# A change to a kernel

A Trainium2 kernel in Tile for eight cores. Each change is traced through the code before it is run; then its result is given, and at the end why.

## The inputs

From the reference program:

~~~python
kernel_name = 'mk_prb_d1_jaxref_r8_92d24f'
~~~

The reference program's inputs, by name, type and shape, before any split over the cores:

~~~text
L0_attn_x: bfloat16 [2, 1024, 128]
L0_attn_in_proj_w: bfloat16 [4, 384, 128]
L0_attn_in_proj_b: bfloat16 [4, 384]
L0_attn_out_proj_w: bfloat16 [4, 128, 128]
L0_attn_out_proj_b: bfloat16 [4, 128]
L0_attn_ffn1_w: bfloat16 [4, 512, 128]
L0_attn_ffn1_b: bfloat16 [4, 512]
L0_attn_ffn2_w: bfloat16 [4, 128, 512]
L0_attn_ffn2_b: bfloat16 [4, 128]
L0_attn_ln1_w: bfloat16 [4, 128]
L0_attn_ln1_b: bfloat16 [4, 128]
L0_attn_ln2_w: bfloat16 [4, 128]
L0_attn_ln2_b: bfloat16 [4, 128]
L0_attn_final_w: bfloat16 [128]
L0_attn_final_b: bfloat16 [128]
L0_ffn_router_w: bfloat16 [128, 8]
L0_ffn_router_b: bfloat16 [8]
L0_ffn_w1: bfloat16 [8, 128, 512]
L0_ffn_b1: bfloat16 [8, 512]
L0_ffn_w2: bfloat16 [8, 512, 128]
L0_ffn_b2: bfloat16 [8, 128]
~~~

## The kernel

This version passes the check below. Lines that stand in the diff are not repeated here, as marked.

~~~python
import math
import concourse.bass as bass
import concourse.tile as tile
from concourse import mybir
BF = mybir.dt.bfloat16
F32 = mybir.dt.float32
I32 = mybir.dt.int32
U32 = mybir.dt.uint32
ALU = mybir.AluOpType
ACT = mybir.ActivationFunctionType
# ... lines 11 to 16 stand in the diff
SLOTS = [(0,), (1,), (2,), (3,), (4,), (5, 6, 7)]
EXPERTS = {0: [0, 1], 1: [2, 3], 2: [4, 5], 3: [6, 7]}
def nq(kb):
    return 128 - 16 * kb
def input_shard_spec():
    return {}
def kernel(tc, ins, outs):
    nc = tc.nc
    out = outs[0]
    g = {k[3:]: v for k, v in ins.items()}
    with (
        tc.sbuf_pool(name="const", bufs=1) as cp,
        tc.sbuf_pool(name="recv", bufs=1) as rp,
        tc.sbuf_pool(name="work", bufs=2) as wp,
        tc.psum_pool(name="ps_s", bufs=2) as ps_s,
        tc.psum_pool(name="ps_o", bufs=2) as ps_o,
        tc.psum_pool(name="ps_m", bufs=2) as ps_m,
        tc.manual_schedule(engines={ET.Activation, ET.PE, ET.Pool}),
    ):
        def misc(dt=F32, name="misc"):
            return ps_m.tile([128, 2048 // (4 if dt == F32 else 2)], dt, name=name, tag="misc")
        def edge(b, dt, name):
            if b == 1:
                return misc(dt, name)
            return ps_o.tile([128, 2048 // (4 if dt == F32 else 2)], dt, name=name, tag="o")
        pid_sp = nc.sync.partition_id()
        pid_v = nc.vector.partition_id()
        xin = cp.tile([128, NB, 128], BF, name="xin")
        for b in range(NB):
            src = g["attn_x"][b].rearrange("(k c j) d -> c k j d", k=8, c=8, j=16)
            nc.sync.dma_start(out=xin[:, b], in_=src[bass.ds(pid_sp, 1)])
        wi_n = cp.tile([128, L, 3, 128], BF, name="wi_n")
        nc.scalar.dma_start(out=wi_n[:, 0], in_=g["attn_in_proj_w"][0].rearrange("(c o) d -> o c d", c=3))
        vec_n = cp.tile([8, 128], BF, name="vec_n")
        nc.scalar.dma_start(out=vec_n[0:4, :], in_=g["attn_ln1_w"][:, :])
        nc.scalar.dma_start(out=vec_n[4:8, :], in_=g["attn_ln1_b"][:, :])
        pb_n = cp.tile([4, 384], BF, name="pb_n")
        nc.scalar.dma_start(out=pb_n[:], in_=g["attn_in_proj_b"][:, :])
        wo_n = cp.tile([128, L, 128], BF, name="wo_n")
        nc.sync.dma_start(out=wo_n[:], in_=g["attn_out_proj_w"][:, :, :].rearrange("l o i -> o l i"))
        vec2_n = cp.tile([56, 128], BF, name="vec2_n")
        nc.sync.dma_start(out=vec2_n[0:16, :], in_=g["attn_ffn1_b"].rearrange("l (c f) -> (l c) f", c=4))
        nc.sync.dma_start(out=vec2_n[16:48, :], in_=g["ffn_b1"].rearrange("e (c f) -> (e c) f", c=4))
        nc.sync.dma_start(out=vec2_n[48:52, :], in_=g["attn_ln2_w"][:, :])
        nc.sync.dma_start(out=vec2_n[52:56, :], in_=g["attn_ln2_b"][:, :])
        w1_n = cp.tile([128, L, 4, 128], BF, name="w1_n")
        w2_n = cp.tile([128, L, 512], BF, name="w2_n")
        nc.sync.dma_start(out=w1_n[:, 0], in_=g["attn_ffn1_w"][0].rearrange("(c f) d -> f c d", c=4))
        nc.sync.dma_start(out=w2_n[:, 0], in_=g["attn_ffn2_w"][0])
        bo_bc = cp.tile([128, L, 128], BF, name="bo_bc")
        nc.sync.dma_start(out=bo_bc[:], in_=g["attn_out_proj_b"][:, :].partition_broadcast(128))
        rw = cp.tile([128, NE], BF, name="rw")
        nc.sync.dma_start(out=rw[:], in_=g["ffn_router_w"][:, :])
        rb = cp.tile([128, NE], BF, name="rb")
        nc.sync.dma_start(out=rb[:], in_=g["ffn_router_b"][:].partition_broadcast(128))
        b2_bc = cp.tile([128, L, 128], BF, name="b2_bc")
        nc.sync.dma_start(out=b2_bc[:], in_=g["attn_ffn2_b"][:, :].partition_broadcast(128))
        mb2 = cp.tile([NE, 128], BF, name="mb2")
        nc.sync.dma_start(out=mb2[:], in_=g["ffn_b2"][:, :])
        fb = cp.tile([128, 128], BF, name="fb")
        nc.sync.dma_start(out=fb[:], in_=g["attn_final_b"][:].partition_broadcast(128))
        w1e = cp.tile([128, NE, 512], BF, name="w1e")
        w2e = cp.tile([128, NE, 4, 128], BF, name="w2e")
        def load_experts(es):
            for e in es:
                nc.sync.dma_start(out=w1e[:, e], in_=g["ffn_w1"][e])
                nc.sync.dma_start(out=w2e[:, e], in_=g["ffn_w2"][e].rearrange("(c f) d -> f c d", c=4))
        def load_layer(l):
            nc.sync.dma_start(out=wi_n[:, l], in_=g["attn_in_proj_w"][l].rearrange("(c o) d -> o c d", c=3))
            nc.sync.dma_start(out=w1_n[:, l], in_=g["attn_ffn1_w"][l].rearrange("(c f) d -> f c d", c=4))
            nc.sync.dma_start(out=w2_n[:, l], in_=g["attn_ffn2_w"][l])
        load_experts([0, 1])
        load_layer(1)
        load_experts([2, 3])
        load_layer(2)
        load_layer(3)
        load_experts([4, 5, 6, 7])
        fw = cp.tile([128, 128], BF, name="fw")
        nc.sync.dma_start(out=fw[:], in_=g["attn_final_w"][:].partition_broadcast(128))
        neg_half = cp.tile([128, 4], F32, name="neg_half")
        nc.gpsimd.memset(neg_half[:], -0.5)
        ident = cp.tile([128, 128], BF, name="ident")
        nc.gpsimd.memset(ident[:], 1.0)
        nc.gpsimd.affine_select(out=ident[:], in_=ident[:], compare_op=ALU.is_equal, fill=0.0,
                                base=0, pattern=[[-1, 128]], channel_multiplier=1)
# ... lines 102 to 109 stand in the diff
                       allow_small_or_imprecise_dtypes=True)
# ... lines 111 to 120 stand in the diff
            mv = wp.tile([128, 2], F32, name=f"mv{tagp}", tag=f"mv{tagp}")
            nc.vector.bn_aggr(mv[:], st[:])
            return mv
        def ln_apply(x, mv, out_t, tagp):
            ve = wp.tile([128, 1], F32, name=f"ve{tagp}", tag=f"ve{tagp}")
            nc.vector.tensor_scalar(ve[:], mv[:, 1:2], EPS, None, ALU.add)
            rs = wp.tile([128, 1], F32, name=f"rs{tagp}", tag=f"rs{tagp}")
            nc.gpsimd.tensor_tensor(rs[:], ve[:], neg_half[:, 0:1], ALU.pow)
# ... lines 129 to 136 stand in the diff
        bob = cp.tile([128, L, 128], F32, name="bob")
        wiU = cp.tile([128, L, 384], BF, name="wiU")
        wiT = cp.tile([128, L, 384], BF, name="wiT")
        woT = cp.tile([128, L, 128], BF, name="woT")
# ... lines 141 to 155 stand in the diff
            nc.vector.tensor_copy(vec2T[:], p[:, 0:56])
            nc.vector.tensor_copy(vec2B[:], p[:, 52:56])
        def prep_in(l):
            p = misc(BF, "wip")
            for c in range(3):
# ... lines 161 to 176 stand in the diff
            nc.tensor.transpose(p[:, 0:128], wo_n[:, l], ident[:])
            nc.vector.tensor_copy(woT[:, l], p[:, 0:128])
        def prep_ob(l):
            p = misc(F32, "wob")
            nc.tensor.matmul(p[:, 0:128], bv[:, l], woT[:, l], start=True, stop=True)
            nc.vector.tensor_add(bob[:, l], p[:, 0:128], bo_bc[:, l])
        def prep_w1(l):
            p = misc(BF, "w1p")
            for c in range(4):
                nc.tensor.transpose(p[:, 128 * c:128 * c + 128], w1_n[:, l, c], ident[:])
            nc.vector.tensor_copy(w1U[:, l], p[:, 0:512])
            nc.vector.tensor_scalar(w1T[:, l], w1U[:, l], vec2T[:, 48 + l:49 + l], None, ALU.mult)
        def prep_w1b(l):
            p = misc(F32, "w1b")
            for c in range(4):
                nc.tensor.matmul(p[:, c:c + 1], w1U[:, l, 128 * c:128 * c + 128], vec2B[:, l:l + 1],
                                 start=True, stop=True)
            nc.vector.tensor_add(b1T[:, l], p[:, 0:4], vec2T[:, 4 * l:4 * l + 4])
        def prep_w2(l):
            p = misc(BF, "w2p")
# ... lines 197 to 214 stand in the diff
                    ln(xres[b][:], xh[:], f"a{b}")
                    yield
                p = edge(b, BF, "xhTp")
                nc.tensor.transpose(p[:, 0:128], xh[:], ident[:])
                xT = wp.tile([128, 128], BF, name=f"xT{b}", tag=f"xT{b}")
# ... lines 220 to 245 stand in the diff
                xb = wp.tile([128, 128], F32, name=f"xb{b}", tag=f"xb{b}")
                nc.gpsimd.tensor_add(xb[:], xres[b][:], bob[:, l])
                xresb[b] = xb
# ... lines 249 to 255 stand in the diff
                    n = nq(kb)
# ... lines 257 to 263 stand in the diff
            def expo(b, kbs, gp):
                s = sbuf_s.pop((b, kbs, gp))
                off = 0
                for kb in kbs:
                    n = nq(kb)
                    pt = P[kb]
                    nc.scalar.activation(
# ... lines 271 to 283 stand in the diff
                for kb in kbs:
                    for h in range(8 * gp, 8 * gp + 8):
                        nc.tensor.matmul(o[:, VW * h:VW * h + VW], P[kb][:, h, :],
                                         vr[l][b][:, 144 * kb + 9 * h:144 * kb + 9 * h + VW],
# ... lines 288 to 297 stand in the diff
                nc.tensor.transpose(p[:, 0:128], at[:].rearrange("p h d -> p (h d)"), ident[:])
                aT = wp.tile([128, 128], BF, name=f"aT{b}", tag=f"aT{b}")
                nc.vector.tensor_copy(aT[:], p[:, 0:128])
                yield
                p = misc(F32, "yp")
                nc.tensor.matmul(p[:, 0:128], aT[:], woT[:, l], start=True, stop=True)
                x1 = wp.tile([128, 128], F32, name=f"x1{b}", tag=f"x1{b}")
                nc.vector.tensor_add(x1[:], p[:, 0:128], xresb[b][:])
                xh = wp.tile([128, 128], BF, name=f"yh{b}", tag=f"yh{b}")
                mv = ln_stats(x1[:], f"b{b}")
                yield
                ln_apply(x1[:], mv, xh[:], f"b{b}")
                yield
                p = misc(BF, "yhTp")
                nc.tensor.transpose(p[:, 0:128], xh[:], ident[:])
                xT = wp.tile([128, 128], BF, name=f"yT{b}", tag=f"yT{b}")
                nc.vector.tensor_copy(xT[:], p[:, 0:128])
                yield
                hp = misc(F32, "hp")
                for c in range(4):
                    nc.tensor.matmul(hp[:, 128 * c:128 * c + 128], w1T[:, l, 128 * c:128 * c + 128], xT[:],
                                     start=True, stop=True)
                x1b = wp.tile([128, 128], F32, name=f"x1b{b}", tag=f"x1b{b}")
                nc.gpsimd.tensor_add(x1b[:], x1[:], b2_bc[:, l])
                res[b] = (x1b, hp)
                yield
            def post2(l, b, x1, hp):
                gT = wp.tile([128, 512], BF, name=f"gT{b}", tag=f"gT{b}")
                for c in range(4):
                    nc.scalar.activation(gT[:, 128 * c:128 * c + 128], hp[:, 128 * c:128 * c + 128], ACT.Gelu,
                                         bias=b1T[:, l, c:c + 1])
                yield
                p = edge(b, F32, "fp")
                for c in range(4):
                    nc.tensor.matmul(p[:, 0:128], gT[:, 128 * c:128 * c + 128], w2T[:, l, c],
                                     start=(c == 0), stop=(c == 3))
                x2 = wp.tile([128, 128], F32, name=f"x2{b}", tag=f"x2{b}")
                nc.vector.tensor_add(x2[:], p[:, 0:128], x1[:])
                xres[b] = x2
                if l + 1 < L:
                    yield from qkv_send(l + 1, b)
                    bias_res(l + 1, b)
                else:
                    yield from final(b)
            def final(b):
                mv = ln_stats(xres[b][:], f"f{b}")
                xc = wp.tile([128, 128], F32, name=f"xc{b}", tag=f"xc{b}")
                ve = wp.tile([128, 1], F32, name=f"vef{b}", tag=f"vef{b}")
                nc.vector.tensor_scalar(ve[:], mv[:, 1:2], EPS, None, ALU.add)
                rs = wp.tile([128, 1], F32, name=f"rsf{b}", tag=f"rsf{b}")
                nc.gpsimd.tensor_tensor(rs[:], ve[:], neg_half[:, 0:1], ALU.pow)
                nc.vector.scalar_tensor_tensor(xc[:], xres[b][:], mv[:, 0:1], fw[:], ALU.subtract, ALU.mult)
                yield
                xs = wp.tile([128, 128], BF, name=f"xs{b}", tag=f"xs{b}")
                nc.vector.scalar_tensor_tensor(xs[:], xc[:], rs[:], acc[b][:], ALU.mult, ALU.add)
                sem = cc.sems[2 * L * NB + b]
                cc.remote_dma_broadcast_einops(fin[b][:], xs[:], remote_sem=sem,
                                               repeat="R (k j) f -> S (k R) j f", sizes={"k": 8})
                cc.wait_inc(sem, 16, acquire=[fin[b][:]])
                dst = out[b].rearrange("(p j) d -> p j d", j=16)
                nc.sync.dma_start(out=dst, in_=fin[b][:])
                yield
            xn = [cp.tile([128, 128], F32, name=f"xn{b}") for b in range(NB)]
            acc = [cp.tile([128, 128], F32, name=f"acc{b}") for b in range(NB)]
            xnT = cp.tile([128, NB, 128], BF, name="xnT")
            xnTf = cp.tile([128, NB, 128], F32, name="xnTf")
            gates = [cp.tile([128, NE], F32, name=f"gate{b}") for b in range(NB)]
            startup = tc.manual_schedule(engines={ET.DVE})
# ... lines 366 to 389 stand in the diff
            vv = cp.tile([128, 2, NB], F32, name="vv")
            for b in range(NB):
                st = wp.tile([128, 6], F32, name="st0", tag="st0")
                nc.vector.bn_stats(st[:], xin[:, b])
                nc.vector.bn_aggr(mvs[:, b], st[:])
            nc.vector.tensor_scalar(vv[:, 0], mvs[:, :, 1], 1.0 + EPS, EPS * EPS, ALU.mult, ALU.add)
            nc.vector.tensor_scalar(vv[:, 1], mvs[:, :, 1], EPS, None, ALU.add)
            rss = cp.tile([128, 2, NB], F32, name="rss")
# ... lines 398 to 404 stand in the diff
                nc.gpsimd.memset(P[kb][:, :, 0:16 * kb], 0.0)
# ... lines 406 to 415 stand in the diff
                                        ALU.subtract, ALU.mult)
            qkv0 = [qkv_send(0, b, xh0[b]) for b in range(NB)]
            for _ in range(2):
                for q in qkv0:
                    next(q)
            for b in range(NB):
# ... lines 422 to 429 stand in the diff
                nc.tensor.transpose(p[:, 0:128], xn[b][:], identf[:])
                nc.vector.tensor_copy(xnTf[:, b], p[:, 0:128])
                nc.gpsimd.tensor_copy(xnT[:, b], xnTf[:, b])
                p = misc(F32, "logit")
# ... lines 434 to 447 stand in the diff
                nc.vector.tensor_scalar(ee[:, 2:3], ee[:, 1:2], 1.0, None, ALU.add)
                g2 = wp.tile([128, 2], F32, name="g2", tag="g2")
                nc.vector.reciprocal(g2[:, 0:1], ee[:, 2:3])
                nc.vector.tensor_mul(g2[:, 1:2], g2[:, 0:1], ee[:, 1:2])
                ga = wp.tile([128, NE], F32, name="ga", tag="ga")
                nc.vector.tensor_scalar(ga[:], hrow[:, 0:NE], ixf[:, 0:1], g2[:, 0:1], ALU.is_equal, ALU.mult)
                gb = wp.tile([128, NE], F32, name="gb", tag="gb")
                nc.vector.tensor_scalar(gb[:], hrow[:, 0:NE], ixf[:, 1:2], g2[:, 1:2], ALU.is_equal, ALU.mult)
                nc.vector.tensor_add(gates[b][:], ga[:], gb[:])
                gbf = wp.tile([128, NE], BF, name="gbf", tag="gbf")
                nc.vector.tensor_copy(gbf[:], gates[b][:])
                p = misc(BF, "gTp")
                nc.tensor.transpose(p[0:NE, 0:128], gbf[:], ident[:])
                gTs = wp.tile([NE, 128], BF, name="gTs", tag="gTs")
                nc.vector.tensor_copy(gTs[:], p[0:NE, 0:128])
                return gTs
            def router3(b, gTs):
                xfb = wp.tile([128, 128], F32, name="xfb", tag="xfb")
                nc.gpsimd.tensor_add(xfb[:], xin[:, b], fb[:])
                p = misc(F32, "gb2")
                nc.tensor.matmul(p[:, 0:128], gTs[:], mb2[:], start=True, stop=True)
                nc.vector.tensor_add(acc[b][:], p[:, 0:128], xfb[:])
            identf = cp.tile([128, 128], F32, name="identf")
            nc.gpsimd.tensor_copy(identf[:], ident[:])
            rwf = cp.tile([128, NE], F32, name="rwf")
            nc.gpsimd.tensor_copy(rwf[:], rw[:])
            def expert1(e):
                hp = ps_s.tile([128, 2, 512], F32, name="mh", tag="s")
                for c in range(4):
                    o = hp[:, c // 2, 256 * (c % 2):256 * (c % 2) + 256]
                    nc.tensor.matmul(o, w1e[:, e, 128 * c:128 * c + 128], xnT[:].rearrange("p a b -> p (a b)"),
                                     start=True, stop=True)
                return hp
            def expert2(e, hp):
                gt = wp.tile([128, 4, NB, 128], BF, name="gt", tag="gt")
                for c in range(4):
                    nc.scalar.activation(gt[:, c].rearrange("p b t -> p (b t)"),
                                         hp[:, c // 2, 256 * (c % 2):256 * (c % 2) + 256], ACT.Gelu,
                                         bias=vec2T[:, 16 + 4 * e + c:17 + 4 * e + c])
                return gt
            def expert3(e, gt):
                p = misc(F32, "mo")
                for b in range(NB):
                    o = p[:, 128 * b:128 * b + 128]
                    for c in range(4):
                        nc.tensor.matmul(o, gt[:, c, b], w2e[:, e, c], start=(c == 0), stop=(c == 3))
                for b in range(NB):
                    nc.vector.scalar_tensor_tensor(acc[b][:], p[:, 128 * b:128 * b + 128], gates[b][:, e:e + 1],
                                                   acc[b][:], ALU.mult, ALU.add)
            rt = {}
            side = {}
            def at_slot(l, i, f):
# ... lines 500 to 505 stand in the diff
                at_slot(0, 9 + b, lambda b=b: rt.__setitem__(b, router2(b, *rt[b])))
                at_slot(0, 11 + b, lambda b=b: router3(b, rt[b]))
            for l in range(L - 1):
                for f, i in zip([prep_in, prep_inb, prep_o, prep_ob, prep_w1, prep_w1b, prep_w2],
                                [14, 15, 16, 17, 19, 20, 21] if l == 0 else [5, 7, 8, 8, 9, 10, 11]):
                    at_slot(l, i, lambda f=f, l=l: f(l + 1))
            units = [(b, kbs, gp) for b in range(NB) for kbs in SLOTS for gp in range(2)]
            LAG = 2
            NU = len(units)
            late = None
            gts = []
            for l in range(L):
                es = EXPERTS[l]
                o = [ps_o.tile([128, 512], F32, name="o", tag="o") for _ in range(NB)]
                res = [None, None]
                for i in range(2):
                    scores(l, *units[i])
                p0 = None
                for i in range(NU):
                    b, kbs, gp = units[i]
                    expo(b, kbs, gp)
                    if i + 2 < NU:
                        scores(l, *units[i + 2])
                    if late is not None and i in (0, 1, 2, 3):
                        next(late, None)
                    if gts and i in (4, 6):
                        expert3(*gts.pop(0))
                    if i >= LAG:
                        av(l, *units[i - LAG], o[units[i - LAG][0]])
                    for f in side.get((l, i), []):
                        f()
                    if i == 11 + LAG:
                        p0 = post1(l, 0, o[0], res)
                    if p0 is not None and i in (13, 14, 15, 17, 18, 20):
                        next(p0)
                c0 = post2(l, 0, *res[0])
                next(c0)
                for i in range(NU - LAG, NU):
                    av(l, *units[i], o[units[i][0]])
                hps = [expert1(es[0])]
                p1 = post1(l, 1, o[1], res)
                next(p1)
                gts = [(es[0], expert2(es[0], hps[0]))]
                next(p1)
                next(c0)
                next(p1)
                hps.append(expert1(es[1]))
                gts.append((es[1], expert2(es[1], hps[1])))
                next(p1)
                if l + 1 < L:
                    next(c0)
                next(p1)
                if l + 1 < L:
                    next(c0)
                next(p1, None)
                late = post2(l, 1, *res[1])
                next(late)
                if l + 1 == L:
                    while gts:
                        expert3(*gts.pop(0))
                    next(c0)
                next(late)
                next(c0, None)
            for _ in late:
                pass
~~~

## The check

Each version is built for the chip and then run in the instruction-level simulator with its race detector on. The run must end, and the outputs must be finite and agree with the reference within bounds. A version can fail by a data race, a semaphore race, a deadlock, NaN or inf, wrong values, a read of memory that it has not written, or a refusal by the build. The simulator fills memory that was never written with NaN and refuses most reads of bytes that still belong to an earlier tile. Tile gives a tile its slot at its first write; tiles of one tag take their slots in the order in which the code first writes them, while other ready work may be reordered; a deadlock over slots is found when the kernel is built. The race detector takes semaphore waits and drains, with what follows from them, as order. Queue order serves between TensorE's matmuls and transposes, except in the row-tile case below; on another engine it does not order a compute instruction's write after an earlier compute instruction's read, whatever the distance. It also counts as data races, when nothing orders them, two engines on one PSUM bank and 32-partition quadrant, reads included; two matmuls from different row tiles of one tiling mode into one bank and quadrant; and two Pool instructions in which different Q7 cores both read or both write the same 16 partitions, the cores being counted from each operand's start partition. A wait on an engine's compute instruction covers its earlier compute instructions. Most reads of SBUF or PSUM bytes last written under another tensor's name are refused, padding included.

## Change 1, to the kernel above

~~~diff
--- before.py
+++ after.py
@@ -11,6 +11,7 @@
 ET = mybir.EngineType
 L, D, H, F, T, NB, NE = 4, 128, 16, 512, 1024, 2, 8
 EPS = 1e-5
+QS = 1.0 / math.sqrt(8.0)
 SLOPES = [2.0 ** (-0.5 * (h + 1)) for h in range(H)]
 GROUPS = [list(range(8))]
 VW = 32
@@ -102,8 +103,11 @@
         ctab = cp.tile([128, 8], F32, name="ctab")
         nc.gpsimd.iota(ctab[:], pattern=[[16, 8]], base=0, channel_multiplier=0,
                        allow_small_or_imprecise_dtypes=True)
-        dist = cp.tile([128, 8, 16], F32, name="dist")
-        nc.gpsimd.iota(dist[:], pattern=[[128, 8], [1, 16]], base=0, channel_multiplier=-1,
+        dist = cp.tile([128, 16], F32, name="dist")
+        nc.gpsimd.iota(dist[:], pattern=[[1, 16]], base=0, channel_multiplier=-1,
+                       allow_small_or_imprecise_dtypes=True)
+        qpos = cp.tile([128, 8, 16], F32, name="qpos")
+        nc.gpsimd.iota(qpos[:], pattern=[[128, 8], [1, 16]], base=0, channel_multiplier=0,
                        allow_small_or_imprecise_dtypes=True)
         hrow = cp.tile([128, 16], F32, name="hrow")
         nc.gpsimd.iota(hrow[:], pattern=[[1, 16]], base=0, channel_multiplier=0,
@@ -111,10 +115,16 @@
         pi = cp.tile([128, 1], I32, name="pi")
         nc.gpsimd.iota(pi[:], pattern=[[0, 1]], base=0, channel_multiplier=1)
         slopes = cp.tile([128, H], F32, name="slopes")
-        floc = cp.tile([128, 16], F32, name="floc")
-        nc.gpsimd.memset(floc[:, 0:8], 1.0)
-        for h in range(8, H):
+        for h in range(2):
             nc.gpsimd.memset(slopes[:, h:h + 1], SLOPES[h])
+        for n in (2, 4, 8):
+            nc.gpsimd.tensor_scalar(slopes[:, n:2 * n], slopes[:, 0:n], 2.0 ** (-n / 2), None, ALU.mult)
+        krow = cp.tile([128, 8, 16, 8], F32, name="krow")
+        nc.gpsimd.iota(krow[64:128], pattern=[[16, 8], [1, 16], [0, 8]], base=0, channel_multiplier=0,
+                       allow_small_or_imprecise_dtypes=True)
+        kblk = cp.tile([128, 8, 16, 8], F32, name="kblk")
+        nc.gpsimd.iota(kblk[64:128], pattern=[[0, 8], [0, 16], [128, 8]], base=0, channel_multiplier=0,
+                       allow_small_or_imprecise_dtypes=True)
         def ln_stats(x, tagp):
             st = wp.tile([128, 6], F32, name=f"st{tagp}", tag=f"st{tagp}")
             nc.vector.bn_stats(st[:], x)
@@ -129,8 +139,8 @@
             nc.vector.tensor_scalar(out_t, x, mv[:, 0:1], rs[:], ALU.subtract, ALU.mult)
         def ln(x, out_t, tagp):
             ln_apply(x, ln_stats(x, tagp), out_t, tagp)
-        vecT = cp.tile([128, 16], F32, name="vecT")
-        vecB = cp.tile([128, 16], BF, name="vecB")
+        vecT = cp.tile([128, 20], F32, name="vecT")
+        vecB = cp.tile([128, 8], BF, name="vecB")
         vec2T = cp.tile([128, 56], F32, name="vec2T")
         vec2B = cp.tile([128, 4], BF, name="vec2B")
         b1T = cp.tile([128, L, 4], F32, name="b1T")
@@ -141,15 +151,19 @@
         w1U = cp.tile([128, L, 512], BF, name="w1U")
         w1T = cp.tile([128, L, 512], BF, name="w1T")
         w2T = cp.tile([128, L, 4, 128], BF, name="w2T")
-        bq = cp.tile([128, L], F32, name="bq")
+        bq = cp.tile([64, L, 2], F32, name="bq")
+        lnq = cp.tile([128, L], F32, name="lnq")
         bv = cp.tile([128, L, 128], BF, name="bv")
         def prep_vec():
             p = misc(BF, "vecp")
             nc.tensor.transpose(p[:, 0:8], vec_n[:, :], ident[0:8, 0:8])
-            nc.tensor.transpose(p[:, 8:12], pb_n[:, 0:128], ident[0:4, 0:4])
-            nc.tensor.transpose(p[:, 12:16], pb_n[:, 256:384], ident[0:4, 0:4])
-            nc.vector.tensor_copy(vecT[:], p[:, 0:16])
-            nc.vector.tensor_copy(vecB[:], p[:, 0:16])
+            nc.tensor.transpose(p[:, 8:12], pb_n[:, 256:384], ident[0:4, 0:4])
+            for gp in range(2):
+                nc.tensor.transpose(p[0:64, 12 + 4 * gp:16 + 4 * gp], pb_n[:, 64 * gp:64 * gp + 64], ident[0:4, 0:4])
+            nc.vector.tensor_copy(vecT[:, 0:12], p[:, 0:12])
+            nc.vector.tensor_copy(vecB[:], p[:, 0:8])
+            nc.vector.tensor_scalar(lnq[:], vecT[:, 0:4], QS, None, ALU.mult)
+            nc.vector.tensor_copy(vecT[0:64, 12:20], p[0:64, 12:20])
         def prep_vec2():
             p = misc(BF, "vec2p")
             nc.tensor.transpose(p[:, 0:56], vec2_n[:, :], ident[0:56, 0:56])
@@ -161,16 +175,22 @@
                 nc.tensor.transpose(p[:, 128 * c:128 * c + 128], wi_n[:, l, c], ident[:])
             if l == 0:
                 nc.scalar.copy(wiU[:, l], p[:, 0:384])
-                nc.vector.tensor_scalar(wiT[:, l], p[:, 0:384], vecT[:, l:l + 1], None, ALU.mult)
+                nc.vector.tensor_scalar(wiT[:, l, 128:384], p[:, 128:384], vecT[:, l:l + 1], None, ALU.mult)
+                nc.vector.tensor_scalar(wiT[:, l, 0:128], p[:, 0:128], lnq[:, l:l + 1], None, ALU.mult)
             else:
                 nc.vector.tensor_copy(wiU[:, l], p[:, 0:384])
-                nc.vector.tensor_scalar(wiT[:, l], wiU[:, l], vecT[:, l:l + 1], None, ALU.mult)
+                nc.vector.tensor_scalar(wiT[:, l, 128:384], wiU[:, l, 128:384], vecT[:, l:l + 1], None, ALU.mult)
+                nc.vector.tensor_scalar(wiT[:, l, 0:128], wiU[:, l, 0:128], lnq[:, l:l + 1], None, ALU.mult)
         def prep_inb(l):
             p2 = misc(F32, "wib")
-            nc.tensor.matmul(p2[:, 0:1], wiU[:, l, 0:128], vecB[:, 4 + l:5 + l], start=True, stop=True)
-            nc.tensor.matmul(p2[:, 1:2], wiU[:, l, 256:384], vecB[:, 4 + l:5 + l], start=True, stop=True)
-            nc.vector.tensor_add(bq[:, l:l + 1], p2[:, 0:1], vecT[:, 8 + l:9 + l])
-            nc.vector.tensor_scalar(bv[:, l], vecT[:, 12 + l:13 + l].to_broadcast([128, 128]), p2[:, 1:2], None,
+            nc.tensor.matmul(p2[:, 0:1], wiU[:, l, 256:384], vecB[:, 4 + l:5 + l], start=True, stop=True)
+            for gp in range(2):
+                nc.tensor.matmul(p2[0:64, 1 + gp:2 + gp], wiU[:, l, 64 * gp:64 * gp + 64], vecB[:, 4 + l:5 + l],
+                                 start=True, stop=True)
+            for gp in range(2):
+                nc.vector.tensor_scalar(bq[:, l, gp:gp + 1], p2[0:64, 1 + gp:2 + gp],
+                                        vecT[0:64, 12 + 4 * gp + l:13 + 4 * gp + l], QS, ALU.add, ALU.mult)
+            nc.vector.tensor_scalar(bv[:, l], vecT[:, 8 + l:9 + l].to_broadcast([128, 128]), p2[:, 0:1], None,
                                     ALU.add)
         def prep_o(l):
             p = misc(BF, "wop")
@@ -197,18 +217,19 @@
             for c in range(4):
                 nc.tensor.transpose(p[:, 128 * c:128 * c + 128], w2_n[:, l, 128 * c:128 * c + 128], ident[:])
             nc.vector.tensor_copy(w2T[:, l].rearrange("p a b -> p (a b)"), p[:, 0:512])
-        kr = [[rp.tile([128, 1024], BF, name=f"kr{l}{b}") for b in range(NB)] for l in range(L)]
+        kr = [[rp.tile([128, 8, 2, 128], BF, name=f"kr{l}{b}") for b in range(NB)] for l in range(L)]
         vr = [[rp.tile([128, 8 * 144 + VW], BF, name=f"vr{l}{b}") for b in range(NB)] for l in range(L)]
         vs = [rp.tile([128, 16, 9], BF, name=f"vs{b}") for b in range(NB)]
         fin = [rp.tile([64, 16, 128], BF, name=f"fin{b}") for b in range(NB)]
         P = [rp.tile([128, 16, 128], BF, name=f"P{kb}") for kb in range(8)]
-        shared = [t[:] for r in kr for t in r] + [t[:, 0:1152] for r in vr for t in r] + [t[:] for t in fin]
+        shared = [t[0:64] for r in kr for t in r] + [t[:, 0:1152] for r in vr for t in r] + [t[:] for t in fin]
         with tc.collective(replica_groups=GROUPS, shared_outs=shared, sems=2 * L * NB + NB) as cc:
             xres = [None, None]
             qexp = [None, None]
             xresb = [None, None]
             qes = [rp.tile([128, 16, 128], BF, name=f"qe{b}") for b in range(NB)]
-            m16 = cp.tile([128, 16, 128], BF, name="m16")
+            m8 = cp.tile([64, 8, 128], BF, name="m8")
+            rec_all = rp.tile([128, L * NB, 16], F32, name="rec_all")
             def qkv_send(l, b, xh=None):
                 if xh is None:
                     xh = wp.tile([128, 128], BF, name=f"xh{b}", tag=f"xh{b}")
@@ -220,26 +241,30 @@
                 nc.vector.tensor_copy(xT[:], p[:, 0:128])
                 yield
                 p = misc(F32, "qkv")
-                nc.tensor.matmul(p[:, 0:128], wiT[:, l, 128:256], xT[:], start=True, stop=True)
-                nc.tensor.matmul(p[:, 128:256], xT[:], wiT[:, l, 256:384], start=True, stop=True)
-                nc.tensor.matmul(p[:, 256:384], wiT[:, l, 0:128], xT[:], start=True, stop=True)
-                kT = wp.tile([128, 128], BF, name=f"kT{b}", tag=f"kT{b}")
-                nc.vector.tensor_copy(kT[:].rearrange("p (j k) -> p k j", k=8),
-                                      p[:, 0:128].rearrange("p (k j) -> p k j", k=8))
+                for gp in range(2):
+                    nc.tensor.matmul(p[0:64, 128 * gp:128 * gp + 128], wiT[:, l, 128 + 64 * gp:192 + 64 * gp], xT[:],
+                                     start=True, stop=True)
+                nc.tensor.matmul(p[:, 256:384], xT[:], wiT[:, l, 256:384], start=True, stop=True)
+                kT = wp.tile([64, 2, 128], BF, name=f"kT{b}", tag=f"kT{b}")
+                nc.vector.tensor_copy(kT[:].rearrange("p g (j k) -> p g k j", k=8),
+                                      p[0:64, 0:256].rearrange("p (g k j) -> p g k j", g=2, k=8))
                 ks, vsem = cc.sems[2 * (NB * l + b)], cc.sems[2 * (NB * l + b) + 1]
-                cc.remote_dma_broadcast_einops(kr[l][b][:].rearrange("p (r f) -> p r f", r=8), kT[:],
+                cc.remote_dma_broadcast_einops(kr[l][b][0:64].rearrange("p r g f -> p r (g f)"), kT[:].rearrange("p g f -> p (g f)"),
                                                remote_sem=ks, repeat="R p f -> S p R f")
-                nc.vector.tensor_tensor(vs[b][:, :, 0:8],
-                                        p[:, 128:256].rearrange("p (h d) -> p h d", h=16),
-                                        floc[:].unsqueeze(2).to_broadcast([128, 16, 8]), ALU.mult)
+                p2 = edge(b, F32, "qp")
+                for gp in range(2):
+                    nc.tensor.matmul(p2[0:64, 128 * gp:128 * gp + 128], wiT[:, l, 64 * gp:64 * gp + 64], xT[:],
+                                     start=True, stop=True)
+                nc.vector.tensor_copy(vs[b][:, :, 0:8], p[:, 256:384].rearrange("p (h d) -> p h d", h=16))
                 cc.remote_dma_broadcast_einops(vr[l][b][:, 0:1152].rearrange("p (k f) -> p k f", k=8), vs[b][:].rearrange("p h d -> p (h d)"),
                                                remote_sem=vsem, repeat="R (k j) f -> S (R j) k f", sizes={"k": 8})
-                qT = wp.tile([128, 128], BF, name=f"qT{b}", tag=f"qT{b}")
-                nc.vector.tensor_scalar(qT[:], p[:, 256:384], bq[:, l:l + 1], 1.0 / math.sqrt(8.0), ALU.add, ALU.mult)
+                qT = wp.tile([64, 2, 128], BF, name=f"qT{b}", tag=f"qT{b}")
                 qe = qes[b]
+                nc.vector.tensor_tensor(qT[:], p2[0:64, 0:256].rearrange("p (g q) -> p g q", g=2),
+                                        bq[:, l].unsqueeze(2).to_broadcast([64, 2, 128]), ALU.add)
                 for gp in range(2):
-                    nc.vector.tensor_tensor(qe[:, 8 * gp:8 * gp + 8], m16[:, 8 * gp:8 * gp + 8],
-                                            qT[:].unsqueeze(1).to_broadcast([128, 8, 128]), ALU.mult)
+                    nc.vector.tensor_tensor(qe[0:64, 8 * gp:8 * gp + 8], m8[:],
+                                            qT[:, gp].unsqueeze(1).to_broadcast([64, 8, 128]), ALU.mult)
                 qexp[b] = qe
                 yield
             def bias_res(l, b):
@@ -249,7 +274,7 @@
             sbuf_s = {}
             def scores(l, b, kbs, gp):
                 if kbs[0] == 0 and gp == 0:
-                    cc.wait_inc(cc.sems[2 * (NB * l + b)], 16, acquire=[kr[l][b][:]])
+                    cc.wait_inc(cc.sems[2 * (NB * l + b)], 16, acquire=[kr[l][b][0:64]])
                 s = ps_s.tile([128, 2, 512], F32, name="s", tag="s")
                 off = 0
                 for kb in kbs:
@@ -257,7 +282,7 @@
                     for gi in range(2):
                         i = 2 * gp + gi
                         nc.tensor.matmul(s[:, gi, off:off + 4 * n].rearrange("p (h q) -> p h q", h=4),
-                                         kr[l][b][:, kb::8], qexp[b][:, 4 * i:4 * i + 4, 16 * kb:128],
+                                         kr[l][b][:, :, gp, kb::8], qexp[b][:, 4 * i:4 * i + 4, 16 * kb:128],
                                          start=True, stop=True)
                     off += 4 * n
                 sbuf_s[(b, kbs, gp)] = s
@@ -271,13 +296,9 @@
                         pt[:, 8 * gp:8 * gp + 8, 16 * kb:128].rearrange("p (g h) q -> p g h q", g=2),
                         s[:, :, off:off + 4 * n].rearrange("p g (h q) -> p g h q", h=4), ACT.Exp)
                     off += 4 * n
-                    if gp == 0:
-                        nc.vector.tensor_tensor(pt[:, 0:8, 16 * kb:128], pt[:, 0:8, 16 * kb:128],
-                                                etab[:, :, 0:n], ALU.mult)
-                    else:
-                        nc.gpsimd.tensor_tensor(pt[:, 8:16, 16 * kb:16 * kb + 16],
-                                                pt[:, 8:16, 16 * kb:16 * kb + 16],
-                                                cmask[:].unsqueeze(1).to_broadcast([128, 8, 16]), ALU.mult)
+                    nc.vector.tensor_tensor(pt[:, 8 * gp:8 * gp + 8, 16 * kb:16 * kb + 16],
+                                            pt[:, 8 * gp:8 * gp + 8, 16 * kb:16 * kb + 16],
+                                            cmask[:].unsqueeze(1).to_broadcast([128, 8, 16]), ALU.min)
             def av(l, b, kbs, gp, o):
                 if kbs[0] == 0 and gp == 0:
                     cc.wait_inc(cc.sems[2 * (NB * l + b) + 1], 16, acquire=[vr[l][b][:, 0:1152]])
@@ -288,10 +309,10 @@
                                          start=(kb == 0 and h == 0), stop=(kb == 7), skip_group_check=True)
             def post1(l, b, o, res):
                 ov = o[:, 0:16 * VW].rearrange("p (h d) -> p h d", d=VW)
-                rec = wp.tile([128, 16], F32, name=f"rec{b}", tag=f"rec{b}")
-                nc.vector.reciprocal(rec[:], ov[:, :, 8])
+                rec = rec_all[:, NB * l + b]
+                nc.vector.reciprocal(rec, ov[:, :, 8])
                 at = wp.tile([128, 16, 8], BF, name=f"at{b}", tag=f"at{b}")
-                nc.vector.tensor_tensor(at[:], ov[:, :, 0:8], rec[:].unsqueeze(2).to_broadcast([128, 16, 8]),
+                nc.vector.tensor_tensor(at[:], ov[:, :, 0:8], rec.unsqueeze(2).to_broadcast([128, 16, 8]),
                                         ALU.mult)
                 yield
                 p = misc(BF, "aTp")
@@ -366,24 +387,45 @@
             startup.__enter__()
             c16 = cp.tile([128, 1], F32, name="c16")
             nc.vector.tensor_copy(c16[:], ctab[:, bass.ds(pid_v, 1)])
-            pf = cp.tile([128, 4], F32, name="pf")
-            pj = cp.tile([128, 2], I32, name="pj")
-            nc.vector.tensor_single_scalar(pj[:, 0:1], pi[:], 4, ALU.arith_shift_right)
-            nc.vector.tensor_single_scalar(pj[:, 1:2], pi[:], 3, ALU.arith_shift_right)
-            nc.vector.tensor_copy(pf[:, 3:4], pi[:])
-            nc.vector.tensor_copy(pf[:, 0:2], pj[:])
-            distc = cp.tile([128, 128], F32, name="distc")
-            nc.vector.tensor_scalar(distc[:], dist[:].rearrange("p a b -> p (a b)"), c16[:], 0.0, ALU.add, ALU.max)
-            tl = cp.tile([128, 1], F32, name="tl")
-            nc.vector.tensor_scalar(tl[:], pf[:, 0:1], 112.0, -512.0, ALU.mult, ALU.add)
-            nc.vector.tensor_scalar(tl[:], tl[:], pf[:, 3:4], c16[:], ALU.add, ALU.add)
-            flarg = cp.tile([128, 8], F32, name="flarg")
-            nc.vector.tensor_scalar(flarg[:], slopes[:, 8:16], tl[:], None, ALU.mult)
-            nc.scalar.activation(floc[:, 8:16], flarg[:], ACT.Exp)
-            m16s = cp.tile([128, 16], F32, name="m16s")
-            nc.vector.tensor_scalar(m16s[:], hrow[:], pf[:, 1:2], None, ALU.is_equal)
+            pf = cp.tile([128, 2], F32, name="pf")
+            pj = cp.tile([128, 1], I32, name="pj")
+            nc.vector.tensor_single_scalar(pj[:], pi[:], 3, ALU.arith_shift_right)
+            nc.vector.tensor_copy(pf[:, 0:1], pj[:])
+            nc.vector.tensor_copy(pf[:, 1:2], pi[:])
+            m8s = cp.tile([64, 8], F32, name="m8s")
+            nc.vector.tensor_scalar(m8s[:], hrow[0:64, 0:8], pf[0:64, 0:1], None, ALU.is_equal)
             cmask = cp.tile([128, 16], BF, name="cmask")
-            nc.vector.tensor_scalar(cmask[:], dist[:, 0, :], c16[:], 0.0, ALU.add, ALU.is_ge)
+            nc.vector.tensor_scalar(cmask[:], dist[:], c16[:], 0.0, ALU.add, ALU.is_ge)
+            nc.vector.tensor_scalar(cmask[:], cmask[:], 3e38, None, ALU.mult)
+            sel = cp.tile([128, 8], F32, name="sel")
+            for i in range(5):
+                nc.vector.tensor_scalar(sel[:, i:i + 1], pf[:, 1:2], 64.0 + i, None, ALU.is_equal)
+            nc.vector.tensor_add(sel[:, 5:6], sel[:, 0:1], sel[:, 1:2])
+            nc.vector.tensor_add(sel[:, 6:7], sel[:, 2:3], sel[:, 3:4])
+            nc.vector.tensor_scalar(qpos[:], qpos[:], c16[:], None, ALU.add)
+            shi = cp.tile([128, H], BF, name="shi")
+            nc.vector.tensor_copy(shi[:], slopes[:])
+            smid = cp.tile([128, H], F32, name="smid")
+            nc.vector.tensor_sub(smid[:], slopes[:], shi[:])
+            selq = cp.tile([128, 3], F32, name="selq")
+            nc.vector.tensor_add(selq[:, 0:1], sel[:, 0:1], sel[:, 2:3])
+            nc.vector.tensor_add(selq[:, 1:2], sel[:, 1:2], sel[:, 3:4])
+            nc.vector.tensor_scalar(selq[:, 2:3], sel[:, 4:5], -1.0, None, ALU.mult)
+            taux = cp.tile([128, H], F32, name="taux")
+            nc.vector.tensor_scalar(taux[:], shi[:], selq[:, 0:1], None, ALU.mult)
+            nc.vector.scalar_tensor_tensor(taux[:], smid[:], selq[:, 1:2], taux[:], ALU.mult, ALU.add)
+            waux = cp.tile([128, H], F32, name="waux")
+            nc.vector.tensor_scalar(waux[:], slopes[:], selq[:, 2:3], None, ALU.mult)
+            for h in range(H):
+                nc.scalar.activation(qes[0][64:128, h], qpos[64:128].rearrange("p a b -> p (a b)"), ACT.Identity,
+                                     scale=waux[64:128, h:h + 1], bias=taux[64:128, h:h + 1])
+            ka = krow[64:128].rearrange("p a b c -> p (a b c)")
+            kb_ = kblk[64:128].rearrange("p a b c -> p (a b c)")
+            nc.vector.tensor_scalar(ka, ka, sel[64:128, 5:6], sel[64:128, 4:5], ALU.mult, ALU.add)
+            for gp in range(2):
+                nc.vector.scalar_tensor_tensor(kr[0][0][64:128, :, gp], kb_.rearrange("p (r f) -> p r f", r=8), sel[64:128, 6:7], ka.rearrange("p (r f) -> p r f", r=8), ALU.mult, ALU.add)
+            nc.vector.tensor_copy(kr[0][1][64:128], kr[0][0][64:128])
+            nc.vector.tensor_copy(qes[1][64:128], qes[0][64:128])
             for kb in range(1, 5):
                 nc.gpsimd.memset(P[kb][:, :, 0:16 * kb], 0.0)
             mvs = cp.tile([128, NB, 2], F32, name="mvs")
@@ -398,7 +440,7 @@
             for i in range(2):
                 nc.gpsimd.tensor_tensor(rss[:, i], vv[:, i], neg_half[:, 0:2], ALU.pow)
             for b in range(NB):
-                nc.gpsimd.tensor_copy(vs[b][:, :, 8], floc[:])
+                nc.gpsimd.memset(vs[b][:, :, 8], 1.0)
             for t in [t for r in vr for t in r]:
                 nc.gpsimd.memset(t[:, 1152:1152 + VW], 0.0)
             for kb in range(5, 8):
@@ -406,10 +448,7 @@
             prep_vec()
             prep_in(0)
             prep_inb(0)
-            nc.scalar.copy(m16[:], m16s[:].unsqueeze(2).to_broadcast([128, 16, 128]))
-            etab = cp.tile([128, 8, 128], BF, name="etab")
-            for h in range(8):
-                nc.scalar.activation(etab[:, h], distc[:], ACT.Exp, scale=-SLOPES[h])
+            nc.scalar.copy(m8[:], m8s[:].unsqueeze(2).to_broadcast([64, 8, 128]))
             xh0 = [cp.tile([128, 128], BF, name=f"xh0{b}") for b in range(NB)]
             for b in range(NB):
                 nc.vector.tensor_scalar(xh0[b][:], xin[:, b], mvs[:, b, 0:1], rss[:, 0, b:b + 1],
@@ -422,8 +461,6 @@
                 nc.gpsimd.tensor_scalar(xn[b][:], xin[:, b], mvs[:, b, 0:1], rss[:, 1, b:b + 1],
                                         ALU.subtract, ALU.mult)
                 xres[b] = xn[b]
-            nc.vector.tensor_tensor(etab[:, :, 0:16], etab[:, :, 0:16],
-                                    cmask[:].unsqueeze(1).to_broadcast([128, 8, 16]), ALU.mult)
             startup.__exit__(None, None, None)
             def router(b):
                 p = misc(F32, "xnTp")
@@ -434,14 +471,14 @@
                 nc.tensor.matmul(p[:, 0:NE], xnTf[:, b], rwf[:], start=True, stop=True)
                 lg = wp.tile([128, NE], F32, name="lg", tag="lg")
                 nc.vector.tensor_add(lg[:], p[:, 0:NE], rb[:])
-                m8 = wp.tile([128, 8], F32, name="m8", tag="m8")
-                nc.vector.max(out=m8[:], in_=lg[:])
+                mx = wp.tile([128, 8], F32, name="mx", tag="mx")
+                nc.vector.max(out=mx[:], in_=lg[:])
                 ix = wp.tile([128, 8], U32, name="ix", tag="ix")
-                nc.vector.max_index(out=ix[:], in_max=m8[:], in_values=lg[:])
+                nc.vector.max_index(out=ix[:], in_max=mx[:], in_values=lg[:])
                 ixf = wp.tile([128, 2], F32, name="ixf", tag="ixf")
                 nc.vector.tensor_copy(ixf[:], ix[:, 0:2])
                 ee = wp.tile([128, 4], F32, name="ee", tag="ee")
-                nc.vector.tensor_sub(ee[:, 0:1], m8[:, 1:2], m8[:, 0:1])
+                nc.vector.tensor_sub(ee[:, 0:1], mx[:, 1:2], mx[:, 0:1])
                 return ixf, ee
             def router2(b, ixf, ee):
                 nc.scalar.activation(ee[:, 1:2], ee[:, 0:1], ACT.Exp)
@@ -500,6 +537,9 @@
                 side.setdefault((l, i), []).append(f)
             for i, f in [(2, prep_o), (3, prep_ob), (4, lambda l: prep_vec2()), (5, prep_w1), (7, prep_w1b), (8, prep_w2)]:
                 at_slot(0, i, lambda f=f: f(0))
+            for l in range(1, L):
+                for b in range(NB):
+                    at_slot(0, 2 * l + b, lambda l=l, b=b: nc.vector.tensor_copy(kr[l][b][64:128], kr[0][0][64:128]))
             for b in range(NB):
                 at_slot(0, 4 + 2 * b, lambda b=b: rt.__setitem__(b, router(b)))
                 at_slot(0, 8, lambda b=b: bias_res(0, b))
~~~

### Trace

1. Hunks in order.
 - `QS` constant.
 - `dist` shrinks to [128,16]; `qpos` [128,8,16] F32 is new.
 - `floc` goes; `slopes` is built by two memsets and three Pool doublings; `krow`, `kblk` [128,8,16,8] F32 are written on partitions 64-127 only.
 - `vecT` has 20 columns, `vecB` 8; `bq` becomes [64,L,2]; `lnq` is new; `prep_vec`, `prep_in`, `prep_inb` are re-indexed.
 - `kr` becomes [128,8,2,128], shared on `t[0:64]`; `m8` replaces `m16`; `rec_all` is new.
 - `qkv_send`: k and q per head half on 64 partitions; q goes to `edge(b, F32, "qp")`.
 - `scores`: wait acquires `kr[l][b][0:64]`, stationary is `kr[l][b][:, :, gp, kb::8]`.
 - `expo`: DVE `min` with `cmask` for both halves.
 - `post1`: `rec_all`.
 - Startup: `sel`, `selq`, `taux`, `waux`, upper halves of `qes` and `kr[0]`.
 - `etab` goes; `m8` in the router becomes `mx`; side slots copy `kr[l][b][64:128]`.

2. Slopes. SLOPES[h] = 2^(-0.5(h+1)). For n=2, columns 2:4 = columns 0:2 × 2^-1; SLOPES[2]=2^-1.5=SLOPES[0]·2^-1. For n=4 the factor is 2^-2, n=8 2^-4. The values agree. Could one Pool instruction read what another Q7 core wrote? Core k reads and writes its own 16 partitions, so no partition crosses cores. The reads are of tracked tiles, and Tile generates the semaphores. This closes.

3. `krow`: Pool iota on `krow[64:128]`, 64 partitions. The pattern [[16,8],[1,16],[0,8]] at (r,j,k) gives 16r+j; `kblk` gives 128k. Flattened per r: f = 8j+k. A K column of rank r at f therefore has position 16r+j+128k. In `qkv_send`, `kT` is written as `(j k)` from token order `(k j)`, so f=8j+k is local token 16k+j, and `xin` puts block k, rank c, row j at global 128k+16c+j. They agree. `kb::8` on the last dimension of `kr` gives j=0..15 for each r, hence 8×16=128 keys with partition order (r j), as `vr`'s `S (R j) k f`.

4. Bias rows. `sel[:, i]` marks partition 64+i. Row 64: `ka`=krow·(sel0+sel1)+sel4, plus kblk·(sel2+sel3). So k rows: 64,65 = krow; 66,67 = kblk; 68 = 1; others 0. q rows: `taux` = shi on 64,66; smid on 65,67; `waux` = -slope on 68; Identity gives scale·qpos+bias. Sum: (shi+smid)(krow+kblk) - slope·qpos = slope·(kpos - qpos), the ALiBi bias. Precision: k rows in bf16: 16r+j ≤ 127 exact; 128k exact. The q row 68 = bf16(-slope·qpos): error constant over keys per query, so the softmax cancels it. For slope 0.707·1023≈723, the bf16 error is up to 2, a factor e^2 common to numerator and denominator; harmless. smid in bf16 leaves a relative error near 2^-17, times 1023: under 0.01. Fine. `kpos` here is rank r's 16r, with global c; `qpos`=128a+b+c16 covers query layout (k j) with a=k. Matches `xT` query order.

5. Is the multiplication by partitions 69-127 zero times finite? `kr` rows there: krow·0+0, kblk·0+0, all finite as both were written on 64:128. `qes` rows there: 0·qpos+0. `qpos` is written on all 128. This closes. `sel` columns 0 to 6 are all written; column 7 is never read. `selq` 0..2 written.

6. The Q upper half is never overwritten: `qkv_send` writes only `qe[0:64, ...]`. `qes` and `kr` come from bufs=1 pool `rp` with distinct names, so no slot is reused. Whether a later exp-step overwrites: none does.

7. Causal mask. `dist[p,b]` = b - p; adding c16 gives (b+16c) - p ≥ 0 as 1/0. Is that the diagonal block? Block kb keys sit at p=16r+j, queries at 16c+b: yes. `tensor_scalar(..., c16, 0.0, add, is_ge)` then times 3e38, in bf16. bf16 maximum is about 3.39e38, so 3e38 rounds finite. `min(pt, 3e38)` keeps and `min(pt, 0)` zeroes. Could exp overflow for masked keys, making inf or NaN? For kpos>qpos in the diagonal block, the bias is up to 0.707·127 ≈ 90 plus q·k. exp(90)=1.2e39 exceeds fp32's 3.4e38, giving +inf in `pt`; then `min(inf, 0)` = 0. The old multiply would have made NaN; `min` avoids that in data. But the check fails for "NaN or inf"; does the simulator object to an inf inside an intermediate? The 3e38 mask chosen with `min` implies that masked infs are consumed; the printed text says "the outputs must be finite". The masked key/query offset is largest for c=0, b=0, p=127: 127·0.707=89.8; overflow threshold is 88.72. So p=126 and 127 for head 0 at rank 0, plus noise of row 68: qpos=0 at a=0 gives no error; at a=7, qpos=896, slope·896=633.6, bf16 spacing 4, error up to 2. The inf lies only where the mask is 0. Unmasked values: up to q·k plus error ≤2, finite. This stays as a risk of a finiteness check on every write, not as a shown failure.

8. Non-diagonal keys: queries 16kb:128 cover blocks a ≥ kb, and for a>kb every key is earlier. Right. The mask slice `16*kb:16*kb+16` is block a=kb. For kb≥1 columns 0:16kb are memset zero once. Row sum: the ones column `vs[b][:, :, 8]` =1.0 gives the denominator. Far keys underflow to 0, but the diagonal survives with bias near ±2 from rounding. Fine.

9. Old `floc` scaling of v removed together with the gp==1 branch's reliance on it; `vs` data and the ones column both drop it. Consistent.

10. q scale. `lnq` = ln1_w·QS scales wiT's q columns; `bq` = (p2 + bias)·QS. `prep_vec` transposes bq columns: 12+4gp+l holds pb_n[l, 64gp+p], p<64; `vecT[:, 8+l]` now is the v bias from 8:12, `vecB` holds 0:8 with ln1_b at 4+l. `prep_inb` reads p2 column 0 for v, 1+gp for q on 0:64. PSUM reads only written portions. The transposes of 2-byte elements with output starts 0, 8, 12, 16 (×2 bytes: 24 and 32) are 4-byte aligned and even in count. `lnq` reads vecT[:, 0:4], written before. No gaps: vecT[64:128, 12:20] is never read.

11. `start=True` groups sharing a bank in `qkv` and `qp`: each is a single matmul to disjoint columns; the cleared bits do no harm since nothing accumulates. PSUM banks: `qp` uses `edge`: misc for b=1, `o` tag for b=0.

12. Does the added `edge(0, ..., "qp")` deadlock on tag `o` (2 bufs)? In layer l, `o[0], o[1]` are created at the head of the loop, but slots come at first write. For l+1<L, c0 = post2(l,0): "fp", then "xhTp", then "qp" of b=0 come on tag `o` after `o[1]` has been read by `post1(l,1)` and `o[0]` is done. First-write order: o[0], o[1], fp (slot of o[0]), xhTp (slot of o[1]), qp (slot of fp). c0's steps: first `next(c0)` gives gT. The last `av` writes o[1]. Then `next(p1)` reads o[1] in `post1` before the next `next(c0)` which writes fp and reads it by `x2`, and goes to `ln` and a yield. Then the third `next(c0)` writes xhTp after `at` has read o[1]; qp waits on fp's read, already issued. Next layer o[0] waits for xhTp, o[1] for qp's DVE read. At l=0 startup, xhTp, qp for b=0, then o. Every predecessor's reader is emitted earlier.

13. For b=1 the misc tag (2 bufs) now carries `qkv`, then `qp`. `late` runs: fp, xhTp, qkv, qp in slots i=0..3 of the next layer. Other misc tiles (expert "mo", prep tiles, router) are emitted whole within their own calls. `post1`'s hp lives long: `hp` held until `post2`'s Gelu. `hp` of b=0 is made at i=20, read at `next(c0)`; hp of b=1 at the last `next(p1)`, read at `next(late)`. In between for b=1: hp then gT immediately. `res` then is read before qkv. Startup: qkv0 for b=0 and b=1 interleaved: xhTp(b1) misc; then for b=0 qkv misc and qp `o`; for b=1 qkv, qp both misc, read in order. This closes: no third live misc tile.

14. PSUM collision: within one tile, `p[:, 256:384]` and `p[0:64, ...]` of `qkv` share a bank; kT's DVE read against the third matmul is same-tensor and serialised by the dependency tracker. Row tiles: K=128 everywhere here, so row tile 0 throughout; the 64-row outputs only alter columns. `prep_vec`'s transposes have K=8 and K=4, from partition 0, where tiles may differ in mode from others; the previous version had the same contraction rows from partition 0, and no second row position arises.

15. DMA: `kr[l][b][0:64].rearrange("p r g f -> p r (g f)")` is 64 × 8 × 256 against `kT` 64 × 256, contiguous. Peers write only 0:64, local DVE writes 64:128: disjoint bytes, so remote arrival races with neither. Increment 16 for the wait is kept as before, with one broadcast per semaphore.

16. The upper `kr[l][b]` for l≥1: written in `at_slot(0, 2*l+b)`, slots 2..7 of layer 0, before layer 1's `scores`. `kr[0]` in startup. `scores` reads all 128 partitions but acquires only 0:64; 64:128 are an ordinary Tile RAW dependency on DVE. `acquire` on a subset could be a question of dependency tracking, but the tile's own DVE writes are recorded by access pattern. The same late-bound names: `lambda l=l, b=b` binds. Good.

17. Manual DVE order at startup. DVE needs `waux`, then ACT writes qes[0], then DVE copies qes[1] from it. ACT then runs `wiU` copy in prep_in(0), later `m8`. `cmask` and `sel` precede. `m8` by ACT comes before `qkv0`'s use. DVE→ACT→DVE order has no cycle: ACT's identity precedes in program order anything needing later DVE. The Pool queue: iotas first, memsets after. `qpos` from Pool then DVE in place. No cycle.

18. Operand quadrants. `nc.vector.tensor_scalar(ka, ka, sel[64:128,...])`: quadrant 2 throughout. `scalar_tensor_tensor(kr[0][0][64:128, :, gp], kb_, sel[64:128], ka)`: all in quadrant 2. `qe[0:64]`, `m8`, `qT`: quadrant 0. `bq` add reads PSUM 0:64 and SBUF 0:64. `smid = slopes - shi` mixes F32 and BF, converted on load. `taux` uses scalar APs of F32. Legal. The output view `[64,8,256]` slices: `kr[0][0][64:128, :, gp]` is [64,8,128], matching `(r f)`.

19. `rec = rec_all[:, NB*l+b]` is [128,16]; distinct per (l,b). `rec.unsqueeze(2)` works on an AP. Space: growth `krow`, `kblk` 8 KiB, kr +8×2 KiB=16 KiB (2048→4096 bytes each), `qpos` with the shrunken `dist` +64 bytes, `rec_all` 512; removed `m16` 4 KiB → `m8` 2 KiB, `etab` 2 KiB, `distc` 512. Net near 20 KiB. Large listed tiles: w1e 8, w2e 8, wi_n 3, w1_n 4, w2_n 4, wiU/wiT 6, w1U/w1T 8, w2T 4, bo/b2/wo/woT 4, bob 2, kr 32, vr 8×2368=18.5, P 32, qes 8, fin 8, krow/kblk 8, work tags perhaps 25. The sum of these is near 190 KiB at most; the smaller tiles left out add to it, and the whole still stays below about 208.

20. Forecast. No race, slot cycle or unwritten read came out of the steps. The riskiest new access is `expo`'s exp of masked keys, where inf may be formed; `ALU.min` with 0 from `cmask` closes it in value, and the full-partition `kr` read is closed by the startup writes and the slot 2..7 copies. The residual risk is an inf check on intermediates or an unseen builder rule. A pass is expected.

Verdict before the run: it passes the check (chance of passing: 66 in 100).

### Result

The version was refused by the build.

~~~text
AssertionError: matmul: the stationary operand (lhsT) lowers to [[2048, 128], [256, 8], [8, 16]], which must be a [K, M] pattern with exactly one free dimension (got 3 dims including the partition dim); slice or rearrange lhsT so its free dims merge (the compiler back end: "RHS AP can only have one free dimension")
~~~

## Trying a fix

The message prints the lowered stationary operand of the `scores` matmul, `kr[l][b][:, :, gp, kb::8]`: 128 partitions of row 2048, then 8 ranks at step 256, then 16 rows at step 8. Sixteen steps of 8 span 128 elements, but the next rank starts 256 later, because `kr` became `[128, 8, 2, 128]` with the head half inside the rank. The two free dims cannot merge, while lhsT may have one. The old `kr[l][b][:, kb::8]` had one. A repair has to make row and rank steps merge for both halves. Ordering each rank's 256 elements as (j g k) gives step 16, and 16 times 16 is 256. This keeps the broadcast contiguous per rank, where putting the half outside the rank would split each sender's run. The `kT` copy and startup bias rows must follow.

~~~diff
--- before.py
+++ after.py
@@ -218,5 +218,5 @@
                 nc.tensor.transpose(p[:, 128 * c:128 * c + 128], w2_n[:, l, 128 * c:128 * c + 128], ident[:])
             nc.vector.tensor_copy(w2T[:, l].rearrange("p a b -> p (a b)"), p[:, 0:512])
-        kr = [[rp.tile([128, 8, 2, 128], BF, name=f"kr{l}{b}") for b in range(NB)] for l in range(L)]
+        kr = [[rp.tile([128, 2048], BF, name=f"kr{l}{b}") for b in range(NB)] for l in range(L)]
         vr = [[rp.tile([128, 8 * 144 + VW], BF, name=f"vr{l}{b}") for b in range(NB)] for l in range(L)]
         vs = [rp.tile([128, 16, 9], BF, name=f"vs{b}") for b in range(NB)]
@@ -246,9 +246,9 @@
                                      start=True, stop=True)
                 nc.tensor.matmul(p[:, 256:384], xT[:], wiT[:, l, 256:384], start=True, stop=True)
-                kT = wp.tile([64, 2, 128], BF, name=f"kT{b}", tag=f"kT{b}")
-                nc.vector.tensor_copy(kT[:].rearrange("p g (j k) -> p g k j", k=8),
-                                      p[0:64, 0:256].rearrange("p (g k j) -> p g k j", g=2, k=8))
+                kT = wp.tile([64, 256], BF, name=f"kT{b}", tag=f"kT{b}")
+                nc.vector.tensor_copy(kT[:].rearrange("p (j c) -> p c j", c=16),
+                                      p[0:64, 0:256].rearrange("p (c j) -> p c j", c=16))
                 ks, vsem = cc.sems[2 * (NB * l + b)], cc.sems[2 * (NB * l + b) + 1]
-                cc.remote_dma_broadcast_einops(kr[l][b][0:64].rearrange("p r g f -> p r (g f)"), kT[:].rearrange("p g f -> p (g f)"),
+                cc.remote_dma_broadcast_einops(kr[l][b][0:64].rearrange("p (r f) -> p r f", r=8), kT[:],
                                                remote_sem=ks, repeat="R p f -> S p R f")
                 p2 = edge(b, F32, "qp")
@@ -283,5 +283,5 @@
                         i = 2 * gp + gi
                         nc.tensor.matmul(s[:, gi, off:off + 4 * n].rearrange("p (h q) -> p h q", h=4),
-                                         kr[l][b][:, :, gp, kb::8], qexp[b][:, 4 * i:4 * i + 4, 16 * kb:128],
+                                         kr[l][b][:, 8 * gp + kb::16], qexp[b][:, 4 * i:4 * i + 4, 16 * kb:128],
                                          start=True, stop=True)
                     off += 4 * n
@@ -424,5 +424,7 @@
             nc.vector.tensor_scalar(ka, ka, sel[64:128, 5:6], sel[64:128, 4:5], ALU.mult, ALU.add)
             for gp in range(2):
-                nc.vector.scalar_tensor_tensor(kr[0][0][64:128, :, gp], kb_.rearrange("p (r f) -> p r f", r=8), sel[64:128, 6:7], ka.rearrange("p (r f) -> p r f", r=8), ALU.mult, ALU.add)
+                nc.vector.scalar_tensor_tensor(kr[0][0][64:128].rearrange("p (m c) -> p m c", c=16)[:, :, 8 * gp:8 * gp + 8],
+                                               kb_.rearrange("p (m k) -> p m k", k=8), sel[64:128, 6:7],
+                                               ka.rearrange("p (m k) -> p m k", k=8), ALU.mult, ALU.add)
             nc.vector.tensor_copy(kr[0][1][64:128], kr[0][0][64:128])
             nc.vector.tensor_copy(qes[1][64:128], qes[0][64:128])
~~~

The slice `8 * gp + kb::16` of 2048 columns is one free dim of 128 elements at step 16, in the same (r j) key order as the values. Both bias-row halves still cover all 2048 columns of partitions 64 to 127, and tile sizes and semaphore counts do not change. What may remain is a fault the refusal hid: an infinite masked exponential, rounding in the bias rows beyond the bounds, or a race around the new `qp` tiles. Chance of passing: 71 in 100.

The patched version produced NaN or inf.

~~~text
concourse.bass_interp.WorkerFailure: Worker process crashed during simulation: 1 (exit code 1)
Worker 1 raised bass_rust.NonfiniteError: dt.float32@s_428_set:[[1024, 128], [1, 1024]]_acted has 21 nonfinite elements, 0.016021728515625%
~~~

### A second try, on top of the first

The first try cured the refusal, and a fault it hid now shows. Step 7 named it as a risk. The tile is 128 by 1024, which fits `s` filled by kb=0 (512 columns per `gi`), and 21 of 131072 is the printed 0.016 percent. `_acted` likely marks the result of `ACT.Exp`, so `ALU.min` comes too late. At rank 0 the bias of a masked key reaches 0.707 times 127, about 89.8, above the 88.7 where fp32 exp overflows; rank 1 reaches 78.5 and needs about 10 from q·k. The rows `taux` and `waux` brought this in, since `distc` had clamped head 0. A repair must lower the scores before exp. A constant per query and head cancels in the softmax, so adding 64 to `qpos`, which only these rows read, suffices.

~~~diff
--- before.py
+++ after.py
@@ -403,5 +403,5 @@
             nc.vector.tensor_add(sel[:, 5:6], sel[:, 0:1], sel[:, 1:2])
             nc.vector.tensor_add(sel[:, 6:7], sel[:, 2:3], sel[:, 3:4])
-            nc.vector.tensor_scalar(qpos[:], qpos[:], c16[:], None, ALU.add)
+            nc.vector.tensor_scalar(qpos[:], qpos[:], c16[:], 64.0, ALU.add, ALU.add)
             shi = cp.tile([128, H], BF, name="shi")
             nc.vector.tensor_copy(shi[:], slopes[:])
~~~

Head 0's masked bias now peaks near 0.707 times 63, about 44.5, plus at most 2 of rounding, which leaves about 40 for q·k. A query's own key sits near -45, far above fp32 underflow at about -87, so denominators and reciprocals stay finite and the shift cancels. Rows 64 to 67 scale `qpos` by zero. Remaining risks are values outside the bounds, a race not yet reached, or q·k far larger than assumed. Chance of passing: 76 in 100.

The patched version passed the check.

The passing run confirms that the shift by 64 keeps every exponential finite on these inputs and that the (j g k) layout builds with right values. Each patch cures its fault; neither adds order, and nothing of the change is given up. It does not show which rank worker 1 was, how large q·k grows, or how the version behaves on a chip, where it was not run. No other printed place needs mending.

## Why change 1 failed

The rule for the refusal comes from its message: lhsT must be a [K, M] pattern with exactly one free dimension. Before the change a single strided slice of a flat 1024-column tile kept to it.

The second rule comes from the simulator's `NonfiniteError`: an activation may not produce inf, even where a later `min` would discard it. That `_acted` marks the result of `Exp` is inferred from the name; the run after the second patch, which changes only the scores that go into `Exp`, bears it out. Before the change the masked keys of heads 0 to 7 got no positive bias before `Exp`, as `distc` was clamped at 0 and applied as a factor afterwards.

On a chip. The build refuses this version, so no program exists and nothing reaches a chip.

The trace in hindsight. Step 3 stopped short. It said "`kb::8` on the last dimension of `kr` gives j=0..15 for each r, hence 8×16=128 keys", which settles key order and count but never forms the steps. It assumed that two indexed dimensions are as good an lhsT as one. The old line with a single `kb::8` was the hint. No later step tested the shape: step 14 looked at PSUM banks and row tiles, and step 18 at VectorE's operands.

Step 15 called the send contiguous without relating that layout to the matmul read.

Step 7 worked out that masked keys can reach exp(89.8), above fp32's range, and rightly kept a check on intermediates as a risk. Step 20 let `min` close it "in value" and named the same check as a residual risk. The run after the first patch raised exactly that risk. The patched version lowers the scores before `Exp` by a term that is constant over the keys of each query and head.

Two details of order are also false, though neither bears on the faults. Step 13 puts `late`'s `fp` in slots i=0..3 of the next layer, but the second `next(late)` emits it at the end of its own layer; `xhTp` follows at i=0, and `qkv` and `qp` both at i=1. Step 17 says "iotas first, memsets after" of the Pool queue, but the memsets of `neg_half` and `ident` stand before the iotas, and those of `slopes` before the iotas of `krow` and `kblk`.

To carry over. When a change gives a matmul's stationary operand a new tile layout, write out its [step, count] pairs and check that all free dimensions merge into one; a correct element order and count do not show this. When it moves a bias ahead of an exponential, bound the masked entries too, since for this check masking afterwards comes too late.
